# A change to a kernel

A Trainium2 kernel in raw Bass. Each change is traced through the code before it is run; then its result is given, and at the end why.

## The inputs

From the reference program:

~~~python
kernel_name = 'mk_cond_resid_d4_seqx_r4_a94a6c'
~~~

The reference program's inputs, by name, type and shape:

~~~text
x: float32 [4, 512, 256]
cond_8: float32 [4, 8]
L0_cond_skill_gate: float32 [8, 256, 1024]
L0_cond_skill_up: float32 [8, 256, 1024]
L0_cond_skill_down: float32 [8, 1024, 256]
L0_cond_shared_gate: float32 [256, 1024]
L0_cond_shared_up: float32 [256, 1024]
L0_cond_shared_down: float32 [1024, 256]
L1_cond_W_up: float32 [8, 512, 256]
L1_cond_b_up: float32 [8, 512]
L1_cond_W_gate: float32 [8, 512, 256]
L1_cond_b_gate: float32 [8, 512]
L1_cond_W_down: float32 [8, 256, 512]
L1_cond_b_down: float32 [8, 256]
L2_cond_weight: float32 [8, 256, 256]
L2_cond_mask: float32 [256, 256]
L2_cond_bias: float32 [256]
L3_cond_W_base: float32 [256, 256]
L3_cond_b_base: float32 [256]
L3_cond_As: float32 [8, 16, 256]
L3_cond_Bs: float32 [8, 256, 16]
~~~

## The kernel

This version passes the check below. Parts that the changes do not touch are left out, as marked.

~~~python
import numpy as np
import concourse.bass as bass
from concourse import mybir
from contextlib import ExitStack
F32 = mybir.dt.float32
F32R = mybir.dt.float32r
I32 = mybir.dt.int32
U32 = mybir.dt.uint32
ALU = mybir.AluOpType
ACT = mybir.ActivationFunctionType
AX = mybir.AxisListType
P = 128
B, S, D = 4, 512, 256
E = 8
# ... lines 15 to 17 left out
KD = D // P
NQ = S // P
MLP_CHUNKS = I0 // P
CH = 3 * MLP_CHUNKS
C1 = H1 // P
PIECES = CH // 2
RAW_SLOTS = 3
W_SLOTS = 4
KIND = 2 * 3
# ... lines 27 to 29 left out
HALF = S // 2
PREP_AT = {2: "route", 8: "bias"}
# ... lines 32 to 66 left out
def product_of(b, what):
    return ("out", "c", "ca").index(what) + 1 - first(b)
def half_slot(m):
    return slice(None), (m % 4) // 2, slice((m % 2) * HALF, (m % 2 + 1) * HALF)
def last_of_slot(m):
    return m - 3 if m >= 4 else m // 2 - 1
def raw_slot(p):
    return (p - 1) % RAW_SLOTS if p else RAW_SLOTS - 1
def raw_uses(b, p):
    s = raw_slot(p)
    per = sum(raw_slot(q) == s for q in range(1, PIECES))
    return per * b + sum(raw_slot(q) == s for q in range(1, p + 1))
def build(nc, t):
    ctx = ExitStack()
    with ctx:
        def sb(name, shape, dt=F32):
            return ctx.enter_context(nc.sbuf_tensor(name, shape, dt))
        def sem(name):
            return ctx.enter_context(nc.semaphore(name))
        raw = sb("raw", [P, RAW_SLOTS, KIND, 2 * P])
        w_hi = sb("w_hi", [P, W_SLOTS, KIND, P], F32R)
        w_lo = sb("w_lo", [P, W_SLOTS, KIND, P], F32R)
        res_hi = sb("res_hi", [P, 2, KIND, P], F32R)
        res_lo = sb("res_lo", [P, 2, KIND, P], F32R)
        early = sb("early", [P, B * NQ * D])
        x_nat = early[:, :].rearrange("p (b q d) -> p b q d", b=B, q=NQ)
        w2_raw = early[:, :].rearrange("p (g k d) -> p g (k d)", g=E, k=KD)
        x_hi = sb("x_hi", [P, KD, B * S], F32R)
        x_lo = sb("x_lo", [P, KD, B * S], F32R)
        xs = sb("xs", [P, KD, S])
        xs_hi = sb("xs_hi", [P, KD, S], F32R)
        xs_lo = sb("xs_lo", [P, KD, S], F32R)
        hid = sb("hid", [P, 2, S])
        hid_hi = sb("hid_hi", [P, 2, S], F32R)
        hid_lo = sb("hid_lo", [P, 2, S], F32R)
# ... lines 102 to 134 left out
        out_sb = sb("out_sb", [P, NQ, D])
# ... lines 136 to 139 left out
        ident = sb("ident", [P, P])
        ones = sb("ones", [B, P])
        logits = sb("logits", [B, E])
        top_l = sb("top_l", [B, 8])
        arg_l = sb("arg_l", [B, 8], U32)
        neg_max = sb("neg_max", [B, 1])
        expo = sb("expo", [B, E])
        zsum = sb("zsum", [B, 1])
# ... lines 148 to 155 left out
        wpart = sb("wpart", [B, 2])
        warm = hid[:, 0, 0:P]
        pick_diag = sb("pick_diag", [B, B, PICK])
        picks = sb("picks", [P, B, PICK])
        chosen = sb("chosen", [1, B * 3], I32)
        y_rows = sb("y_rows", [P, B])
        y_lora = sb("y_lora", [P, B])
        bias1_raw = sb("bias1_raw", [P, 2 * C1 + KD])
        bias1 = sb("bias1", [P, 2 * C1 + KD])
        spare = sb("spare", [P, 3])
        mine = sb("mine", [P, PICK])
        bias_dram = nc.dram_tensor("bias_rows", (B, D), F32, kind="Internal").ap()
        bank_a = [ctx.enter_context(nc.psum_tensor(f"bank_a{n}", [P, S], F32)) for n in range(2)]
        bank_b = [ctx.enter_context(nc.psum_tensor(f"bank_b{n}", [P, S], F32)) for n in range(2)]
        out0 = ctx.enter_context(nc.psum_tensor("out0", [P, KD, S], F32))
        tail = ctx.enter_context(nc.psum_tensor("tail", [P, KD, S], F32))
# ... lines 172 to 178 stand in the diff
        turn_in = sem("turn_in")
        y_in = sem("y_in")
        bias_rows_out = sem("bias_rows_out")
        bias_rows_in = sem("bias_rows_in")
        x_turn = sem("x_turn")
        l3_turn = sem("l3_turn")
        bias_row_ready = sem("bias_row_ready")
        l3_in = sem("l3_in")
        w1_in = sem("w1_in")
        bias1_in = sem("bias1_in")
        rows_moved = sem("rows_moved")
        last_stored = sem("last_stored")
        const_pool = sem("const_pool")
        const_dve = sem("const_dve")
        route_step = sem("route_step")
        exp_done = sem("exp_done")
# ... lines 195 to 198 left out
        a_ready = sem("a_ready")
        b_ready = sem("b_ready")
# ... lines 201 to 208 left out
        tail_ready = sem("tail_ready")
        tail_free = sem("tail_free")
# ... lines 211 to 213 left out
        x_hi_ready = sem("x_hi_ready")
# ... lines 215 to 227 left out
        x0_turned = sem("x0_turned")
        first_hi = sem("first_hi")
        first_lo = sem("first_lo")
        first_x_lo = sem("first_x_lo")
        first_in = sem("first_in")
        second_hi = sem("second_hi")
        second_lo = sem("second_lo")
        first_down_hi = sem("first_down_hi")
        bank0_done = sem("bank0_done")
        end_hi = sem("end_hi")
        end_f = sem("end_f")
        end_half1 = sem("end_half1")
        end_lo = sem("end_lo")
        end_rows = sem("end_rows")
        block = ctx.enter_context(nc.Block())
        def wait(eng, semaphore, value):
            if not (isinstance(value, int) and value <= 0):
# ... lines 245 to 250 stand in the diff
            s = (i - 2) % W_SLOTS
            return w_hi[:, s], w_lo[:, s]
        @block.sync
        def _(sp):
            def load_piece(p, after, gate, up, down):
                s, c = raw_slot(p), (2 * p) % MLP_CHUNKS
                if after is not None:
                    sp.wait_ge(split_lo, after)
                cols = slice(c * P, (c + 2) * P)
                for n, w in ((0, gate), (2, up)):
                    sp.dma_start(raw[:, s, n:n + 2, :],
                                 w.rearrange("(k p) i -> p k i", p=P)[:, :, cols]).then_inc(raw_in[s], 16)
                for c2 in range(2):
                    sp.dma_start(raw[:, s, 4:6, c2 * P:(c2 + 1) * P],
                                 down[(c + c2) * P:(c + c2 + 1) * P, :]
                                 .rearrange("p (j d) -> p j d", j=KD)).then_inc(raw_in[s], 16)
            shared = [t["L0_cond_shared_" + n] for n in ("gate", "up", "down")]
            skill = [t["L0_cond_skill_" + n] for n in ("gate", "up", "down")]
            def expert_pieces(b, n, between={}):
                e = sp.value_load(chosen[0:1, bass.ds(b * 3 + n, 1)], min_val=0, max_val=E - 1)
                rows = [w[bass.ds(e, 1)].rearrange("a r c -> (a r) c") for w in skill]
                for p in range(4 * (n + 1), 4 * (n + 2)):
                    if p % 4 in between:
                        between[p % 4]()
                    load_piece(p, splits_done(b, 2 * (p - RAW_SLOTS) + 1), *rows)
            def load_l1(e, raw1, name):
                w = t["L1_cond_" + name][bass.ds(e, 1)].rearrange("a (n j) (k q i) -> q j (a k) n i", j=32, q=4, i=32)
                for q in range(4):
                    sp.dma_start(raw1[32 * q:32 * (q + 1)].rearrange("j k (n i) -> j k n i", i=32), w[q])\
                        .then_inc(w1_in, 16)
            l1_weights = ((raw_gate1, "W_gate"), (raw_down1, "W_down"), (raw_up1, "W_up"))
            x_rows = t["x"].rearrange("b (q p) d -> b p q d", q=NQ)
            def load_x(b):
                blocks = t["x"][b].rearrange("(n j) (k q i) -> q j k n i", j=32, q=4, i=32)
# ... lines 285 to 298 stand in the diff
            load_piece(2, None, *shared)
            load_piece(3, splits_done(0, 1), *shared)
            for b in range(1, B):
                load_x(b)
            sp.wait_ge(chosen_ready, 1)
            expert_pieces(0, 0)
            free = ((l3_turn, 2),
                    (tail_free, PREPS.index("bias") + 1),
                    (l3_lo, 1))
            def load_first_l1(n):
                sp.wait_ge(*free[n])
                load_l1(sp.value_load(chosen[0:1, 2:3], min_val=0, max_val=E - 1), *l1_weights[n])
            expert_pieces(0, 1, {0: lambda: load_first_l1(0), 1: lambda: load_first_l1(1), 2: lambda: load_first_l1(2)})
            with sp.Fori(1, B) as b:
                for p in range(1, 4):
                    last = max(q for q in range(1, PIECES) if raw_slot(q) == raw_slot(p))
                    load_piece(p, splits_done(b - 1, 2 * last + 1), *shared)
                sp.wait_ge(turn_f, 3 * C1 * b)
                e = sp.value_load(chosen[0:1, bass.ds(b * 3 + 2, 1)], min_val=0, max_val=E - 1)
# ... lines 318 to 321 left out
            for h in range(2):
                sp.wait_ge(out_ready, 2 * (B - 1) + 1 + 2 * h)
                sp.dma_start(t["out"][B - 1].rearrange("(q p) d -> p q d", q=NQ)[:, 2 * h:2 * h + 2],
                             out_sb[:, 2 * h:2 * h + 2, :]).then_inc(last_stored, 16)
            sp.wait_ge(last_stored, 32)
        @block.gpsimd
        def _(pool):
            pool.dma_start(logits[:, :], t["cond_8"]).then_inc(cond_in, 16)
            nc.gpsimd.memset(ident[:, :], 0.0).then_inc(const_pool, 1)
            pool.wait_ge(const_pool, 1)
            nc.gpsimd.affine_select(out=ident[:, :], in_=ident[:, :], compare_op=ALU.not_equal, fill=1.0, base=0,
# ... lines 333 to 336 left out
            for q in range(4):
                rows = slice(32 * q, 32 * (q + 1))
# ... lines 339 to 355 left out
            pool.wait_ge(tail_ready, PREPS.index("x") + 1)
# ... lines 357 to 360 left out
            def load_biases(b):
                e = pool.value_load(chosen[0:1, bass.ds(b * 3 + 2, 1)], min_val=0, max_val=E - 1)
                for n, name in enumerate(("b_up", "b_gate", "b_down")):
# ... lines 364 to 367 left out
            def store(b):
                pool.wait_ge(out_ready, 2 * (b + 1))
                pool.dma_start(t["out"][bass.ds(b, 1)].rearrange("a (q p) d -> p (a q) d", q=NQ),
# ... lines 371 to 384 left out
        def _(act):
            def split(b, i):
                p = i // 2
                act.wait_ge(raw_in[raw_slot(p)], 64 * raw_uses(b, p))
                if i - W_SLOTS >= 2:
                    wait(act, down_done, hiddens_before(b) + hidden_of(b, i - W_SLOTS) + 1)
                elif not first(b):
                    last = max(c for c in range(CH) if c >= 2 and (c - i) % W_SLOTS == 0)
                    act.wait_ge(down_done, hiddens_before(b) - CH + last + 1)
                nc.scalar.activation(split_slots(i)[0], raw[:, raw_slot(p), :, (i % 2) * P:(i % 2 + 1) * P],
                                     ACT.Copy).then_inc(split_hi, 1)
            def activate(b, n, func, bias=None):
                act.wait_ge(a_ready, hiddens_before(b) + n + 1)
                wait(act, hid_lo_ready, hiddens_before(b) + n - 1)
                kw = {} if bias is None else {"bias": bias}
                nc.scalar.activation(hid[:, n % 2], bank_a[n % 2][:, :], func, **kw).then_inc(act_ready, 1)
            def hidden_hi(b, n):
                act.wait_ge(hid_ready, hiddens_before(b) + n + 1)
                wait(act, down_done, hiddens_before(b) + n - 1)
                nc.scalar.activation(hid_hi[:, n % 2], hid[:, n % 2], ACT.Copy).then_inc(hid_hi_ready, 1)
            def prep_hi(what):
                if what == "bias":
                    act.wait_ge(l3_in, 48)
                    nc.scalar.activation(a3_hi[:, :], a3, ACT.Copy).then_inc(l3_hi, 1)
                    act.wait_ge(l3_f, 1)
                    nc.scalar.activation(b3_y_hi[:, :], b3_y, ACT.Copy).then_inc(l3_hi, 1)
            def later_x_hi(b):
                act.wait_ge(x_turn, b)
                nc.scalar.activation(x_hi[:, :, b * S:(b + 1) * S], x_turned[b].rearrange("p (k s) -> p k s", k=KD), ACT.Copy)\
                    .then_inc(x_hi_ready, 1)
            def turn_chunk_hi(b, c):
                act.wait_ge(turn_f, 3 * (C1 * b + c + 1))
                nc.scalar.activation(w1_hi[:, c].rearrange("p n m -> p (n m)"), turned_w, ACT.Copy).then_inc(turn_hi, 1)
# ... lines 418 to 423 left out
            def weights_split_hi(hi, whole, ready):
                act.wait_ge(*ready)
                nc.scalar.activation(hi[:, :], whole, ACT.Copy).then_inc(weights_hi, 1)
            def residual_hi(b, stage):
                for k in range(KD):
                    act.wait_ge(xs_ready, 4 * (b - 1) + 2 * stage + k + 1)
                    nc.scalar.activation(xs_hi[:, k], xs[:, k], ACT.Copy).then_inc(xs_hi_ready, 1)
            def second_half_highs(stage):
                for k in range(KD):
                    act.wait_ge(end_f, KD * (2 * stage + 1) + k + 1)
                    nc.scalar.activation(xs_hi[:, k, HALF:S], xs[:, k, HALF:S], ACT.Copy).then_inc(end_half1, 1)
            def last_l1():
                act.wait_ge(bias1_staged, B)
                nc.scalar.activation(spare[:, 0:1], bias1[:, 0:1], ACT.Silu)
                for m in range(2 * C1):
                    slot = half_slot(m)
                    act.wait_ge(a_ready, hiddens_before(B) + m + 1)
                    act.wait_ge(hid_lo_ready, hiddens_before(B) + last_of_slot(m))
                    nc.scalar.activation(hid[slot], bank_a[m % 2][:, 0:HALF], ACT.Silu,
                                         bias=bias1[:, m % C1:m % C1 + 1]).then_inc(act_ready, 1)
# ... lines 444 to 447 left out
                    nc.scalar.activation(hid_hi[slot], hid[slot], ACT.Copy).then_inc(hid_hi_ready, 1)
            def batch(b, with_tail):
                for i in range(CH):
# ... lines 451 to 460 left out
                    if first(b) and i in X_HI_AT:
                        later_x_hi(X_HI_AT[i])
                    if with_tail:
                        if i == 0:
                            residual_hi(b, 0)
                        if i == L1_AFTER:
                            l1_chunks(b, n + 1)
                        if i == X2_AT:
                            residual_hi(b, 1)
                    if i == C_AT:
                        weights_split_hi(c3_hi, c3[:, :], (weights_f, b + 1))
                    if i == CA_AT:
                        weights_split_hi(ca_hi, tail[:, 1, :], (tail_ready, tails_before(b) + product_of(b, "ca")))
                    if i == A_SPLIT_AT:
                        weights_split_hi(a2_hi, a2[:, :], (a2_step, A_STEPS * (b + 1)))
                    if turned(i - 1) is not None:
# ... lines 477 to 490 stand in the diff
                batch(b, True)
            last_l1()
            second_half_highs(1)
        @block.vector
        def _(dve):
            def split(b, i):
                dve.wait_ge(split_hi, highs_done(b, i))
                hi, lo = split_slots(i)
                nc.vector.tensor_tensor(lo, raw[:, raw_slot(i // 2), :, (i % 2) * P:(i % 2 + 1) * P],
                                        hi.bitcast(F32), ALU.subtract).then_inc(split_lo, 1)
            def hidden(b, n, weight=None, bias=None):
                dve.wait_ge(act_ready, hiddens_before(b) + n + 1)
                dve.wait_ge(b_ready, hiddens_before(b) + n + 1)
                tile, bank = hid[:, n % 2], bank_b[n % 2][:, :]
                if bias is not None:
                    ins = nc.vector.scalar_tensor_tensor(tile, bank, bias, tile, ALU.add, ALU.mult)
                elif weight is not None:
                    ins = nc.vector.scalar_tensor_tensor(tile, bank, weight, tile, ALU.mult, ALU.mult)
                else:
                    ins = nc.vector.tensor_tensor(tile, bank, tile, ALU.mult)
                ins.then_inc(hid_ready, 1)
            def hidden_lo(b, n):
                dve.wait_ge(hid_hi_ready, hiddens_before(b) + n + 1)
                nc.vector.tensor_tensor(hid_lo[:, n % 2], hid[:, n % 2], hid_hi[:, n % 2].bitcast(F32),
                                        ALU.subtract).then_inc(hid_lo_ready, 1)
            def turn_chunk(b, c):
# ... lines 517 to 519 left out
                for n, block in enumerate((raw_up1[:, :, c * P:(c + 1) * P], raw_gate1[:, :, c * P:(c + 1) * P],
# ... lines 521 to 523 left out
            def turn_chunk_lo(b, c):
                dve.wait_ge(turn_f, 3 * (C1 * b + c + 1))
                dve.wait_ge(turn_hi, C1 * b + c + 1)
                hi, lo = (w[:, c].rearrange("p n m -> p (n m)") for w in (w1_hi, w1_lo))
                nc.vector.tensor_tensor(lo, turned_w, hi.bitcast(F32), ALU.subtract).then_inc(turn_lo, 1)
            def l1_chunks(b, n0):
                for c in range(C1):
                    if c == 0:
                        dve.wait_ge(bias1_staged, b)
                    hidden(b, n0 + c, bias=bias1[:, C1 + c:C1 + c + 1])
# ... lines 534 to 540 left out
            def a2_steps(b, i):
# ... lines 542 to 547 left out
                elif n < E:
                    ins = nc.vector.scalar_tensor_tensor(a2[:, :], w2_raw[:, n, :], mine[:, 5 + n:6 + n], a2[:, :],
                                                         ALU.mult, ALU.add)
                elif n == E:
                    ins = nc.vector.tensor_tensor(a2[:, :], a2[:, :], mask_nat[:, :], ALU.mult)
                else:
                    for k in range(KD):
                        block_k = a2[:, k * D + k * P:k * D + (k + 1) * P]
                        ins = nc.vector.tensor_tensor(block_k, block_k, ident[:, :], ALU.add)
# ... lines 557 to 559 left out
            def c3_sum(b):
                dve.wait_ge(tail_ready, tails_before(b) + product_of(b, "c"))
                nc.vector.tensor_tensor(c3[:, :], tail[:, 0, :], base_t[:, :, :].rearrange("p k d -> p (k d)"), ALU.add)\
                    .then_inc(weights_f, 1)
            def weights_split_lo(b, n, hi, lo, whole):
                dve.wait_ge(weights_hi, 3 * b + n)
                nc.vector.tensor_tensor(lo[:, :], whole, hi[:, :].bitcast(F32), ALU.subtract).then_inc(weights_lo, 1)
            def residual_lo(b, stage):
                for k in range(KD):
                    dve.wait_ge(xs_hi_ready, 4 * (b - 1) + 2 * stage + k + 1)
                    nc.vector.tensor_tensor(xs_lo[:, k], xs[:, k], xs_hi[:, k].bitcast(F32), ALU.subtract)\
                        .then_inc(xs_lo_ready, 1)
            def x_sum(b):
                for k in range(KD):
                    cols = batch_cols(b)
                    nc.vector.tensor_tensor(xs[:, k], x_lo[:, k, cols].bitcast(F32), x_hi[:, k, cols].bitcast(F32),
# ... lines 576 to 582 left out
            def x2(b, n_last):
                dve.wait_ge(down_done, hiddens_before(b) + n_last + 1)
                for k in range(KD):
                    nc.vector.scalar_tensor_tensor(xs[:, k], tail[:, k, :], bias1[:, 2 * C1 + k:2 * C1 + k + 1],
                                                   xs[:, k], ALU.add, ALU.add).then_inc(xs_ready, 1)
                residual_lo(b, 1)
            def output_rows(b, q, tiles, sums):
                row = bias_all[:, bass.ds(b - 1, 1)].broadcast_to([P, tiles, D])
                nc.vector.tensor_tensor(out_sb[:, q:q + tiles], sums.rearrange("p (q d) -> p q d", q=tiles), row,
                                        ALU.add).then_inc(out_ready, 1)
            def output(b):
                dve.wait_ge(bias_rows_in, 16)
                dve.wait_ge(tail_ready, tails_before(b) + product_of(b, "out"))
                dve.wait_ge(rows_moved, 16 * b)
                for h in range(2):
                    output_rows(b, 2 * h, 2, tail[:, h, :])
            def half(tensor, k, h):
                return tensor[:, k, h * HALF:(h + 1) * HALF]
# ... lines 601 to 605 left out
            def end_highs(stage, products, done):
                for k in range(KD):
                    dve.wait_ge(*done[k])
                    end_sum(stage, 0, k, products, half(xs_hi, k, 0)).then_inc(end_hi, 1)
            def end_floats(stage, h, products, done=None):
                for k in range(KD):
                    if done:
                        dve.wait_ge(*done[k])
                    end_sum(stage, h, k, products, half(xs, k, h)).then_inc(end_f, 1)
            def end_lows(stage, h):
                for k in range(KD):
# ... lines 617 to 621 left out
                    nc.vector.tensor_tensor(half(xs_lo, k, h), half(xs, k, h), half(xs_hi, k, h).bitcast(F32),
                                            ALU.subtract).then_inc(end_lo, 1)
            def last_tail():
                first_down = ((down_done, hiddens_before(B) + C1),) * 2
                meanwhile = {0: lambda: end_floats(0, 1, out0), 1: lambda: end_lows(0, 1),
                             5: lambda: end_highs(1, tail, first_down), 6: lambda: end_lows(1, 0)}
                for m in range(2 * C1):
                    slot, c = half_slot(m), m % C1
                    dve.wait_ge(act_ready, hiddens_before(B) + m + 1)
                    dve.wait_ge(b_ready, hiddens_before(B) + m + 1)
                    nc.vector.scalar_tensor_tensor(hid[slot], bank_b[m % 2][:, 0:HALF], bias1[:, C1 + c:C1 + c + 1],
# ... lines 633 to 636 left out
                    nc.vector.tensor_tensor(hid_lo[slot], hid[slot], hid_hi[slot].bitcast(F32), ALU.subtract)\
                        .then_inc(hid_lo_ready, 1)
                    if m == C1 + 1:
                        end_floats(1, 0, tail)
# ... lines 641 to 643 left out
                for n, (q, tiles, sums) in enumerate(((0, 2, bank_a[0][:, :]), (2, 1, bank_a[1][:, 0:D]),
                                                      (3, 1, bank_b[1][:, 0:D]))):
                    dve.wait_ge(end_rows, n + 1)
                    output_rows(B, q, tiles, sums)
# ... lines 648 to 652 left out
            def prep(what):
                dve.wait_ge(tail_ready, PREPS.index(what) + 1)
                if what == "route":
                    sums = tail[:, 0, 0:B * PICK]
                    nc.vector.tensor_copy(chosen[0:1, :].rearrange("p (b n) -> p b n", n=3),
                                          sums[0:1, :].rearrange("p (b n) -> p b n", n=PICK)[:, :, 2:5])\
                        .then_inc(chosen_ready, 1)
                    ins = nc.vector.tensor_copy(picks[:, :, :].rearrange("p b n -> p (b n)"), sums)
                else:
                    dve.wait_ge(rows_moved, 16)
                    nc.vector.tensor_tensor(bias_row[:, :], tail[0:B, 0, 0:D], bias3_b[:, :], ALU.add)\
                        .then_inc(bias_row_ready, 1)
                    dve.wait_ge(l3_hi, 1)
                    ins = nc.vector.tensor_tensor(a3_lo[:, :], a3, a3_hi[:, :].bitcast(F32), ALU.subtract)
                ins.then_inc(tail_free, 1)
            def x_turn_blocks(b):
                dve.wait_ge(x_in[b], 64)
                nc.vector.transpose(x_turned[b], early[:, b * NQ * D:(b + 1) * NQ * D]).then_inc(x_turn, 1)
            def later_x_lo(b):
                dve.wait_ge(x_turn, b)
                dve.wait_ge(x_hi_ready, KD + b)
                cols = slice(b * S, (b + 1) * S)
                nc.vector.tensor_tensor(x_lo[:, :, cols], x_turned[b].rearrange("p (k s) -> p k s", k=KD),
                                        x_hi[:, :, cols].bitcast(F32), ALU.subtract).then_inc(x_lo_ready, 1)
            def l3_turn_blocks():
# ... lines 678 to 683 left out
                for k in range(KD):
                    block_k = base_t[:, k, k * P:(k + 1) * P]
                    nc.vector.tensor_tensor(block_k, block_k, ident[:, :], ALU.add)
                dve.wait_ge(l3_in, 48)
                chain(nc.vector.tensor_tensor_reduce(out=u3_work, in0=a3, in1=bias2_rows, scale=1.0,
                                                     scalar=0.0, op0=ALU.mult, op1=ALU.add, accum_out=u3[:, :]))
# ... lines 690 to 696 left out
            def l3_operand_lo():
                dve.wait_ge(l3_hi, 2)
                nc.vector.tensor_tensor(b3_y_lo[:, :], b3_y, b3_y_hi[:, :].bitcast(F32), ALU.subtract).then_inc(l3_lo, 1)
            route_steps = [0]
            def step(ins):
                route_steps[0] += 1
                ins.then_inc(route_step, 1)
                dve.wait_ge(route_step, route_steps[0])
            def route_maximum():
                dve.wait_ge(cond_in, 16)
                step(nc.vector.max(top_l[:, :], logits[:, :]))
                step(nc.vector.max_index(arg_l[:, :], top_l[:, :], logits[:, :]))
                step(nc.vector.tensor_scalar(neg_max[:, :], top_l[:, 0:1], -1.0, None, ALU.mult))
            def route_top2():
                dve.wait_ge(exp_done, 1)
                step(nc.vector.reciprocal(zrec[:, :], zsum[:, :]))
                step(nc.vector.tensor_scalar(prob[:, :], expo[:, :], zrec[:, 0:1], None, ALU.mult))
# ... lines 714 to 716 left out
            def route_shares():
# ... lines 718 to 722 left out
                nc.vector.tensor_copy(pick[:, 5:PICK], logits[:, :])
# ... lines 724 to 726 left out
                step(nc.vector.tensor_tensor(pick_diag[:, :, :], pick[:, :].unsqueeze(1).broadcast_to([B, B, PICK]),
                                             ident[0:B, 0:B].unsqueeze(2).broadcast_to([B, B, PICK]), ALU.mult))
                assert route_steps[0] == ROUTE_STEPS, route_steps
            def batch(b, with_tail):
                for i in range(CH):
# ... lines 732 to 746 left out
                    if first(b) and i in PREP_AT:
                        prep(PREP_AT[i])
                        if PREP_AT[i] == "route":
                            dve.wait_ge(tail_free, PREPS.index("route") + 1)
# ... lines 751 to 761 left out
                    if with_tail:
                        if i == 0:
                            x1(b)
                            weights_split_lo(b - 1, 3, ca_hi, ca_lo, tail[:, 1, :])
# ... lines 766 to 775 left out
                        weights_split_lo(b, 1, c3_hi, c3_lo, c3[:, :])
                    if A_FROM <= i <= A_FROM + E + 1:
                        a2_steps(b, i)
                    if i == A_SPLIT_AT:
                        weights_split_lo(b, 2, a2_hi, a2_lo, a2[:, :])
                    if turned(i) is not None:
                        turn_chunk(b, turned(i))
                    if turned(i - 1) is not None:
                        turn_chunk_lo(b, turned(i - 1))
                    if i == XSUM_AT:
                        x_sum(b)
            nc.vector.memset(warm, 0.0).then_inc(warm_ready, 1)
            nc.vector.memset(ones[:, :], 1.0).then_inc(const_dve, 1)
            def first_down_parts(c):
                part = raw[:, raw_slot(0), 4:6, c * P:(c + 1) * P]
                dve.wait_ge(first_down_in[c], 16)
                nc.vector.tensor_copy(res_hi[:, c, 4:6], part).then_inc(first_down_hi, 1)
# ... lines 793 to 816 stand in the diff
                batch(b, True)
            stage_bias1(B)
            dve.wait_ge(xsum_ready, 2 * B)
            end_highs(0, out0, ((bank0_done, 1), (down_done, hiddens_before(B))))
            end_floats(0, 0, out0)
            end_lows(0, 0)
            weights_split_lo(B - 1, 3, ca_hi, ca_lo, tail[:, 1, :])
            dve.wait_ge(bias1_staged, B)
            last_tail()
        @block.tensor
        def _(pe):
            def product(out, w_hi_, w_lo_, v_hi, v_lo, start, stop):
                nc.tensor.matmul(out, w_hi_, v_hi, start=start, stop=False)
                nc.tensor.matmul(out, w_hi_, v_lo, start=False, stop=False)
                return nc.tensor.matmul(out, w_lo_, v_hi, start=False, stop=stop)
            def gate_up(b, pair, weights, v_hi, v_lo):
                hi, lo = weights
                wait_pair_free(b, pair)
                for bank, n, done in ((bank_a, 0, a_ready), (bank_b, 2, b_ready)):
                    for k in range(KD):
                        ins = product(bank[pair % 2][:, :], hi[:, n + k], lo[:, n + k], v_hi(k), v_lo(k), k == 0, k == KD - 1)
                    ins.then_inc(done, 1)
            def down(b, n, weights, banks, start, stop):
                hi, lo = weights
                pe.wait_ge(hid_hi_ready, hiddens_before(b) + n + 1)
                for j in range(KD):
                    nc.tensor.matmul(banks[:, j, :], hi[:, 4 + j], hid_hi[:, n % 2], start=start, stop=False)
                    nc.tensor.matmul(banks[:, j, :], lo[:, 4 + j], hid_hi[:, n % 2], start=False, stop=False)
                pe.wait_ge(hid_lo_ready, hiddens_before(b) + n + 1)
                for j in range(KD):
                    ins = nc.tensor.matmul(banks[:, j, :], hi[:, 4 + j], hid_lo[:, n % 2], start=False, stop=stop)
                ins.then_inc(down_done, 1)
            def wait_pair_free(b, pair):
# ... lines 850 to 870 stand in the diff
                if i >= 2:
                    pe.wait_ge(split_lo, splits_done(b, i))
                elif first(b):
                    pe.wait_ge(second_lo, 1)
                gate_up(b, hidden_of(b, i), split_slots(i),
                        lambda k: x_hi[:, k, batch_cols(b)], lambda k: x_lo[:, k, batch_cols(b)])
            def l0_down(b, i):
                if i == 0 and first(b):
                    pe.wait_ge(split_lo, 1)
                if i == 0 and not first(b):
                    pe.wait_ge(xs_ready, 4 * (b - 1) + 2)
                down(b, hidden_of(b, i), split_slots(i), out0, i == 0, i == CH - 1)
            def last_down(b):
                down(b, -1, split_slots(CH - 1), out0, False, True)
            def last_down_banks():
                hi, lo = split_slots(CH - 1)
                tile = (hiddens_before(B) - 1) % 2
                pe.wait_ge(hid_lo_ready, hiddens_before(B))
                for j, done in ((0, bank0_done), (1, down_done)):
                    product(out0[:, j, :], hi[:, 4 + j], lo[:, 4 + j], hid_hi[:, tile], hid_lo[:, tile], False, True)\
                        .then_inc(done, 1)
# ... lines 892 to 896 left out
            def l1_down(b, c, n):
                if c == 0:
                    pe.wait_ge(weights_lo, 3 * b)
                down(b, n, (w1_hi[:, c], w1_lo[:, c]), tail, c == 0, c == C1 - 1)
            def c_product(b):
                if first(b):
                    pe.wait_ge(tail_free, len(PREPS))
# ... lines 904 to 906 left out
                for k in range(KD):
                    rows, cols = slice(k * P, (k + 1) * P), bass.ds(b * D, D)
                    ins = product(tail[:, 0, k * D:(k + 1) * D], a3_hi[:, rows], a3_lo[:, rows],
                                  b3_y_hi[:, cols], b3_y_lo[:, cols], True, True)
                ins.then_inc(tail_ready, 1)
            def ca_product(b):
                pe.wait_ge(weights_lo, 3 * b + 2)
                for j in range(KD):
                    for k in range(KD):
                        rows = slice(k * D + j * P, k * D + (j + 1) * P)
                        cols = slice(k * D, (k + 1) * D)
                        ins = product(tail[:, 1, j * D:(j + 1) * D], a2_hi[:, rows], a2_lo[:, rows],
                                      c3_hi[:, cols], c3_lo[:, cols], k == 0, k == KD - 1)
                ins.then_inc(tail_ready, 1)
            def x4_tiles(tiles, bank_of):
                for q in tiles:
                    rows = slice(q * P, (q + 1) * P)
                    for k in range(KD):
                        cols = slice(k * D, (k + 1) * D)
                        ins = product(bank_of(q), xs_hi[:, k, rows], xs_lo[:, k, rows], ca_hi[:, cols], ca_lo[:, cols],
                                      k == 0, k == KD - 1)
                return ins
            def x4(b):
                pe.wait_ge(xs_lo_ready, 4 * (b - 1) + 4)
                x4_tiles(range(NQ), lambda q: tail[:, q // 2, (q % 2) * D:(q % 2 + 1) * D]).then_inc(tail_ready, 1)
            def last_tail():
                def first_halves():
                    items = ((0, 0), (0, 2), (1, 0), (1, 2))
                    place = lambda m, n: (bank_b if n else bank_a)[m][:, 0:HALF]
                    for k in range(KD):
                        pe.wait_ge(end_hi, k + 1)
                        for m, n in items:
                            if k == 0 and n == 0:
                                pe.wait_ge(hid_ready, hiddens_before(B) + m - 1)
                            nc.tensor.matmul(place(m, n), w1_hi[:, m, n + k], xs_hi[:, k, 0:HALF], start=k == 0, stop=False)
                            nc.tensor.matmul(place(m, n), w1_lo[:, m, n + k], xs_hi[:, k, 0:HALF], start=False, stop=False)
                    pe.wait_ge(end_lo, KD)
                    for m, n in items:
                        for k in range(KD):
                            ins = nc.tensor.matmul(place(m, n), w1_hi[:, m, n + k], xs_lo[:, k, 0:HALF],
                                                   start=False, stop=k == KD - 1)
                        ins.then_inc(b_ready if n else a_ready, 1)
                def gate_up_half(m):
                    h, c = m // C1, m % C1
                    cols = slice(h * HALF, (h + 1) * HALF)
                    pe.wait_ge(end_lo, KD * (h + 1))
                    for bank, n, done, left in ((bank_a, 0, a_ready, act_ready), (bank_b, 2, b_ready, hid_ready)):
                        pe.wait_ge(left, hiddens_before(B) + m - 1)
                        for k in range(KD):
                            ins = product(bank[m % 2][:, 0:HALF], w1_hi[:, c, n + k], w1_lo[:, c, n + k],
                                          xs_hi[:, k, cols], xs_lo[:, k, cols], k == 0, k == KD - 1)
                        ins.then_inc(done, 1)
                def down_half(m):
                    h, c = m // C1, m % C1
                    cols, slot = slice(h * HALF, (h + 1) * HALF), half_slot(m)
                    pe.wait_ge(hid_lo_ready, hiddens_before(B) + m + 1)
                    for j in range(KD):
                        ins = product((tail, out0)[h][:, j, cols], w1_hi[:, c, 4 + j], w1_lo[:, c, 4 + j],
# ... lines 965 to 968 left out
                def last_x4():
                    tiles = ((bank_a[1][:, 0:D], 2), (bank_b[1][:, 0:D], 3))
                    rows = lambda q: slice(q * P, (q + 1) * P)
                    for k in range(KD):
                        cols = slice(k * D, (k + 1) * D)
                        pe.wait_ge(end_half1, KD + k + 1)
                        for bank, q in tiles:
                            nc.tensor.matmul(bank, xs_hi[:, k, rows(q)], ca_hi[:, cols], start=k == 0, stop=False)
                            nc.tensor.matmul(bank, xs_hi[:, k, rows(q)], ca_lo[:, cols], start=False, stop=False)
                    pe.wait_ge(end_lo, 4 * KD)
                    for bank, q in tiles:
                        for k in range(KD):
                            ins = nc.tensor.matmul(bank, xs_lo[:, k, rows(q)], ca_hi[:, k * D:(k + 1) * D],
                                                   start=False, stop=k == KD - 1)
                        ins.then_inc(end_rows, 1)
                pe.wait_ge(turn_lo, C1 * B)
                first_halves()
                for m in range(2, 2 * C1):
                    gate_up_half(m)
                    if m == 2:
                        pe.wait_ge(weights_lo, 3 * B)
                    down_half(m - 2)
                down_half(2 * C1 - 2)
                pe.wait_ge(end_lo, 3 * KD)
                pe.wait_ge(hid_ready, hiddens_before(B) + 2 * C1 - 1)
                place = lambda q: bank_a[0][:, q * D:(q + 1) * D]
                x4_tiles((0,), place)
                down_half(2 * C1 - 1)
                x4_tiles((1,), place).then_inc(end_rows, 1)
                last_x4()
            def prep(what):
# ... lines 1000 to 1014 stand in the diff
                    pe.wait_ge(l3_turn, 3)
                    rows = tail[0:B, 0, 0:D]
                    nc.tensor.matmul(rows, u3_y[:, :], b3_t[:, :], start=True, stop=False)
                    for k in range(KD):
                        ins = nc.tensor.matmul(rows, bias2_m[:, k], base_t[:, k], start=False, stop=k == KD - 1)
                ins.then_inc(tail_ready, 1)
            def batch(b, with_tail):
                for i in range(CH):
                    l0_gate_up(b, i)
                    if first(b) and i in PREP_AT:
                        prep(PREP_AT[i])
                    if i == 0:
                        if with_tail:
                            last_down(b)
                    elif with_tail and i == X2_AT:
                        l1_down(b, C1 - 1, hidden_of(b, L1_AFTER) + C1)
# ... lines 1031 to 1035 left out
                            for c in range(C1):
                                l1_gate_up(b, c, n0 + 1 + c)
                                if c == 0:
                                    l0_down(b, i)
                                else:
                                    l1_down(b, c - 1, n0 + c)
                        if i == OUT_AT:
                            x4(b)
                    if i == C_AT:
                        c_product(b)
                    if i == CA_AT:
                        ca_product(b)
            def warm_up(times):
                for _ in range(times):
                    nc.tensor.matmul(out0[:, 0, 0:P], warm, warm, start=True, stop=True)
            pe.wait_ge(warm_ready, 1)
# ... lines 1052 to 1058 stand in the diff
            last_down_banks()
            last_tail()
INPUTS = ["x", "cond_8", "L0_cond_skill_gate", "L0_cond_skill_up", "L0_cond_skill_down", "L0_cond_shared_gate",
          "L0_cond_shared_up", "L0_cond_shared_down", "L1_cond_W_up", "L1_cond_b_up", "L1_cond_W_gate",
          "L1_cond_b_gate", "L1_cond_W_down", "L1_cond_b_down", "L2_cond_weight", "L2_cond_mask", "L2_cond_bias",
          "L3_cond_W_base", "L3_cond_b_base", "L3_cond_As", "L3_cond_Bs"]
def kernel(**inputs):
    import numpy as np
    import concourse.bacc as bacc
    from concourse import mybir
    from concourse.bass_utils import run_bass_kernel_spmd
    nc = bacc.Bacc("TRN2", target_bir_lowering=False, num_devices=1)
    arrays, tensors = {}, {}
    for name in INPUTS:
        a = np.ascontiguousarray(inputs[name])
        arrays[f"in_{name}"] = a
        tensors[name] = nc.dram_tensor(f"in_{name}", a.shape, mybir.dt.from_np(a.dtype), kind="ExternalInput").ap()
    tensors["out"] = nc.dram_tensor("out_x4", (B, S, D), mybir.dt.float32, kind="ExternalOutput").ap()
# ... lines 1077 to 1079 left out
~~~

## The check

Each version is built for the chip and then run in the instruction-level simulator with its race detector on. The run must end, and the outputs must be finite and agree with the reference within bounds. A version can fail by a data race, a semaphore race, a deadlock, NaN or inf, wrong values, a read of memory that it has not written, or a refusal by the build. The simulator fills memory that was never written with NaN and refuses most reads of bytes that still belong to an earlier tile.

## Change 1, to the kernel above

~~~diff
--- before.py
+++ after.py
@@ -172,7 +172,7 @@
         raw_in = [sem(f"raw_in{s}") for s in range(RAW_SLOTS)]
         second_in = sem("second_in")
         first_down_in = [sem(f"first_down_in{c}") for c in range(2)]
-        x0_in = [sem(f"x0_in{k}") for k in range(KD)]
+        x0_in = [sem(f"x0_in{h}") for h in range(2)]
         x_in = [None] + [sem(f"x_in{b}") for b in range(1, B)]
         cond_in = sem("cond_in")
         w2_in = sem("w2_in")
@@ -245,6 +245,8 @@
                 eng.wait_ge(semaphore, value)
         def batch_cols(b):
             return bass.ds(b * S, S)
+        def x0_half(h):
+            return tail[:, h, :].rearrange("p (k s) -> p k s", k=KD)
         def split_slots(i):
             if i < 2:
                 return res_hi[:, i], res_lo[:, i]
@@ -285,14 +287,14 @@
                 for q in range(4):
                     sp.dma_start(early[32 * q:32 * (q + 1), b * NQ * D:(b + 1) * NQ * D]
                                  .rearrange("j (k n i) -> j k n i", k=KD, i=32), blocks[q]).then_inc(x_in[b], 16)
-            for k in range(KD):
-                cols = slice(k * P, (k + 1) * P)
-                sp.dma_start(x_nat[:, 0, :, cols], x_rows[0][:, :, cols]).then_inc(x0_in[k], 16)
             for c in range(2):
-                cols = slice(c * P, (c + 1) * P)
+                cols, tiles = slice(c * P, (c + 1) * P), slice(2 * c, 2 * c + 2)
+                sp.dma_start(x_nat[:, 0, tiles], x_rows[0][:, tiles]).then_inc(x0_in[c], 16)
                 for n, w in ((0, shared[0]), (2, shared[1])):
                     sp.dma_start(raw[:, raw_slot(0), n:n + 2, cols],
                                  w.rearrange("(k p) i -> p k i", p=P)[:, :, cols]).then_inc((first_in, second_in)[c], 16)
+            for c in range(2):
+                cols = slice(c * P, (c + 1) * P)
                 sp.dma_start(raw[:, raw_slot(0), 4:6, cols], shared[2][cols, :].rearrange("p (j d) -> p j d", j=KD))\
                   .then_inc(first_down_in[c], 16)
             load_piece(1, None, *shared)
@@ -477,14 +479,14 @@
                         turn_chunk_hi(b, turned(i - 1))
             act.wait_ge(const_dve, 1)
             nc.scalar.activation(spare[0:B, 1:2], ones[:, 0:1], ACT.Exp)
-            for k, ready in ((0, x0_turned), (1, tail_ready)):
+            for h, ready in enumerate((x0_turned, tail_ready)):
                 act.wait_ge(ready, 1)
-                nc.scalar.activation(x_hi[:, k, 0:S], tail[:, k, :], ACT.Copy).then_inc(x_hi_ready, 1)
-            act.wait_ge(second_in, 32)
-            nc.scalar.activation(res_hi[:, 1, 0:4], raw[:, raw_slot(0), 0:4, P:2 * P], ACT.Copy).then_inc(second_hi, 1)
-            act.wait_ge(route_step, 3)
-            nc.scalar.activation(expo[:, :], logits[:, :], ACT.Exp, bias=neg_max[:, :],
-                                 accum_out=zsum[:, :]).then_inc(exp_done, 1)
+                cols = slice(h * HALF, (h + 1) * HALF)
+                nc.scalar.activation(x_hi[:, :, cols], x0_half(h), ACT.Copy).then_inc(x_hi_ready, 1)
+                if h == 0:
+                    act.wait_ge(route_step, 3)
+                    nc.scalar.activation(expo[:, :], logits[:, :], ACT.Exp, bias=neg_max[:, :],
+                                         accum_out=zsum[:, :]).then_inc(exp_done, 1)
             nc.scalar.activation(spare[0:B, 2:3], ones[:, 0:1], ACT.Gelu_apprx_tanh)
             batch(0, False)
             with act.Fori(1, B) as b:
@@ -793,24 +795,23 @@
                 dve.wait_ge(first_down_hi, c + 1)
                 nc.vector.tensor_tensor(res_lo[:, c, 4:6], part, res_hi[:, c, 4:6].bitcast(F32), ALU.subtract)\
                     .then_inc(split_lo, 1)
-            def first_parts(k):
-                part = raw[:, raw_slot(0), k:4:2, 0:P]
-                dve.wait_ge(first_in, 32)
-                nc.vector.tensor_copy(res_hi[:, 0, k:4:2], part).then_inc(first_hi, 1)
-                dve.wait_ge(first_hi, k + 1)
-                nc.vector.tensor_tensor(res_lo[:, 0, k:4:2], part, res_hi[:, 0, k:4:2].bitcast(F32), ALU.subtract)\
-                    .then_inc(first_lo, 1)
-            first_parts(0)
-            first_parts(1)
-            for k in range(KD):
-                dve.wait_ge(x_hi_ready, k + 1)
-                nc.vector.tensor_tensor(x_lo[:, k, 0:S], tail[:, k, :], x_hi[:, k, 0:S].bitcast(F32), ALU.subtract)\
-                    .then_inc(tail_free if k else first_x_lo, 1)
-                if k == 0:
-                    route_maximum()
-            dve.wait_ge(second_hi, 1)
-            nc.vector.tensor_tensor(res_lo[:, 1, 0:4], raw[:, raw_slot(0), 0:4, P:2 * P], res_hi[:, 1, 0:4].bitcast(F32), ALU.subtract)\
-                .then_inc(second_lo, 1)
+            def first_parts_hi(c, signal):
+                dve.wait_ge((first_in, second_in)[c], 32)
+                nc.vector.tensor_copy(res_hi[:, c, 0:4], raw[:, raw_slot(0), 0:4, c * P:(c + 1) * P]).then_inc(signal, 1)
+            def first_parts_lo(c, hi_signal, signal):
+                dve.wait_ge(hi_signal, 1)
+                nc.vector.tensor_tensor(res_lo[:, c, 0:4], raw[:, raw_slot(0), 0:4, c * P:(c + 1) * P],
+                                        res_hi[:, c, 0:4].bitcast(F32), ALU.subtract).then_inc(signal, 1)
+            first_parts_hi(0, first_hi)
+            route_maximum()
+            first_parts_lo(0, first_hi, first_lo)
+            for h in range(2):
+                cols = slice(h * HALF, (h + 1) * HALF)
+                dve.wait_ge(x_hi_ready, h + 1)
+                nc.vector.tensor_tensor(x_lo[:, :, cols], x0_half(h), x_hi[:, :, cols].bitcast(F32), ALU.subtract)\
+                    .then_inc(tail_free if h else first_x_lo, 1)
+            first_parts_hi(1, second_hi)
+            first_parts_lo(1, second_hi, second_lo)
             first_down_parts(0)
             batch(0, False)
             with dve.Fori(1, B) as b:
@@ -850,21 +851,35 @@
                 if pair >= 2 or not first(b):
                     pe.wait_ge(hid_ready, hiddens_before(b) + pair - 1)
             def first_gate_up():
-                (hi, lo), cols = split_slots(0), slice(0, S)
-                banks = ((bank_a[0][:, :], 0), (bank_b[0][:, :], 2))
-                for k in range(KD):
-                    pe.wait_ge(first_hi, k + 1)
-                    pe.wait_ge(x_hi_ready, k + 1)
-                    for bank, n in banks:
-                        nc.tensor.matmul(bank, hi[:, n + k], x_hi[:, k, cols], start=k == 0, stop=False)
-                    pe.wait_ge(first_lo, k + 1)
-                    for bank, n in banks:
-                        nc.tensor.matmul(bank, lo[:, n + k], x_hi[:, k, cols], start=False, stop=False)
-                    pe.wait_ge(tail_free if k else first_x_lo, 1)
-                    for (bank, n), done in zip(banks, (a_ready, b_ready)):
-                        ins = nc.tensor.matmul(bank, hi[:, n + k], x_lo[:, k, cols], start=False, stop=k == KD - 1)
-                        if k == KD - 1:
+                hi, lo = split_slots(0)
+                banks = ((bank_a[0], 0, a_ready), (bank_b[0], 2, b_ready))
+                pe.wait_ge(first_hi, 1)
+                for h in range(2):
+                    cols = slice(h * HALF, (h + 1) * HALF)
+                    pe.wait_ge(x_hi_ready, h + 1)
+                    for bank, n, done in banks:
+                        for k in range(KD):
+                            nc.tensor.matmul(bank[:, cols], hi[:, n + k], x_hi[:, k, cols], start=k == 0, stop=False)
+                    if h == 0:
+                        turn_x0(1).then_inc(tail_ready, 1)
+                        pe.wait_ge(first_lo, 1)
+                    for bank, n, done in banks:
+                        for k in range(KD):
+                            nc.tensor.matmul(bank[:, cols], lo[:, n + k], x_hi[:, k, cols], start=False, stop=False)
+                    pe.wait_ge(tail_free if h else first_x_lo, 1)
+                    for bank, n, done in banks:
+                        for k in range(KD):
+                            ins = nc.tensor.matmul(bank[:, cols], hi[:, n + k], x_lo[:, k, cols],
+                                                   start=False, stop=k == KD - 1)
+                        if h:
                             ins.then_inc(done, 1)
+            def turn_x0(h):
+                pe.wait_ge(x0_in[h], 16)
+                for k in range(KD):
+                    for q in (2 * h, 2 * h + 1):
+                        ins = nc.tensor.transpose(x0_half(h)[:, k, (q - 2 * h) * P:(q - 2 * h + 1) * P], x_nat[:, 0, q, k * P:(k + 1) * P],
+                                                  ident[:, :])
+                return ins
             def l0_gate_up(b, i):
                 if first(b) and i == 0:
                     return first_gate_up()
@@ -1000,15 +1015,7 @@
                 use = PREPS.index(what)
                 wait(pe, tail_free, use)
                 one = lambda out, lhs, rhs: nc.tensor.matmul(out, lhs, rhs, start=True, stop=True)
-                if what == "x":
-                    for k in range(KD):
-                        pe.wait_ge(x0_in[k], 16)
-                        for q in range(NQ):
-                            ins = nc.tensor.transpose(tail[:, k, q * P:(q + 1) * P], x_nat[:, 0, q, k * P:(k + 1) * P],
-                                                      ident[:, :])
-                        if k == 0:
-                            ins.then_inc(x0_turned, 1)
-                elif what == "route":
+                if what == "route":
                     pe.wait_ge(route_step, ROUTE_STEPS)
                     ins = one(tail[:, 0, 0:B * PICK], ones[:, :], pick_diag[:, :, :].rearrange("p b n -> p (b n)"))
                 else:
@@ -1052,7 +1059,7 @@
             warm_up(WARM)
             pe.wait_ge(const_pool, 2)
             pe.wait_ge(const_dve, 1)
-            prep("x")
+            turn_x0(0).then_inc(x0_turned, 1)
             batch(0, False)
             with pe.Fori(1, B) as b:
                 batch(b, True)
~~~

### Trace

1. Hunks, in order.
   - `x0_in`: still two semaphores, now one per token half.
   - New `x0_half(h)`: `tail[:, h, :]`, one 2 KiB bank, viewed as [128, 2, 256].
   - SP: batch 0 of x arrives by pairs of 128-row tiles, interleaved with the gate/up quarters. The two down loads move behind them.
   - ACT: two copies into `x_hi` by token half, with the Exp between them. The copy into `res_hi[:, 1, 0:4]` is gone.
   - DVE: `first_parts` is replaced by `first_parts_hi` and `first_parts_lo`, for c=0 and c=1. `route_maximum` comes earlier, and `x_lo` is written by half.
   - PE: `first_gate_up` goes by halves of `bank_a[0]`/`bank_b[0]`. `turn_x0` is new, and half 1 is turned inside `first_gate_up`.
   - `prep` loses "x", and `turn_x0(0)` replaces `prep("x")`.

2. Loads. For c=0, `x_nat[:, 0, 0:2]` is [128, 2, 256] and `x_rows[0][:, 0:2]` is [128, 2, 256]; c=1 covers tiles 2 and 3. Each `x0_in[c]` gets one DMA, so 16 means fully landed. `turn_x0(h)` waits `x0_in[h], 16` and reads q = 2h and 2h+1, exactly those tiles over both column blocks. `first_in` gets gate and up for columns 0:128, total 32. `second_in` gets the same for 128:256, total 32. Both waits are for 32, the full count, so no partial DMA completion can satisfy them. The down loads keep `first_down_in[c]`, 16 each. Their later position feeds only `first_down_parts`, which waits on them.

3. Shape of the turn. For h=0, k=0, q=0 the output is `x0_half(0)[:, 0, 0:128]`; q=1 gives 128:256. For h=1, q=2 gives (2-2)*128 = 0 and q=3 gives 128. So `x0_half(h)[p, k, s]` holds x[h*256+s, k*128+p]. ACT writes it to `x_hi[:, :, h*256:(h+1)*256]`, [128, 2, 256] on both sides. That is the layout `x_hi[:, k, token]` that every later matmul reads. Four fp32 transposes fill one bank on disjoint columns with nothing accumulated across them, so cleared bits do no harm.

4. Does the start flag in half 1 destroy half 0? PE order for `bank_a[0]`, h=0: hi·x_hi k=0 with start, k=1 without; lo·x_hi k=0,1; hi·x_lo k=0,1, stop at k=1. Only then does h=1 issue `start=k == 0` on columns 256:512. The Trainium skill's PSUM page says `first_mm` clears the written bits over the whole bank in the quadrants touched, but not the data. Half 0 gets no further matmul after its stop, so nothing there can overwrite a partial sum. Within h=0 the only other PE writes go to `bank_b[0]` and to tail bank 1. The same holds for `bank_b[0]`. The two groups in each bank are sequential. Each covers all six products for its columns, hi·hi, lo·hi and hi·lo over both k, so the values are complete.

5. When are the results announced? `if h: ins.then_inc(done, 1)` fires once per bank, on the last h=1 matmul. `a_ready` and `b_ready` reach 1, as `activate` and `hidden` expect with n=0. Matmuls complete in program order by the TensorE page, so half 0 is finished too. ACT and DVE do not touch these banks before that.

6. Tail bank 1 while bank 0 is in use. PE writes bank 1 in `turn_x0(1)` while DVE may read bank 0 for `x_lo` half 0. ACT copies from bank 1 after `tail_ready` 1, when DVE may still be on bank 0. These are different banks, hence no collision. DVE reads bank 1 only after `x_hi_ready` 2, after ACT's read. Bank 0: ACT reads after `x0_turned` 1, DVE after `x_hi_ready` 1.

7. Counts on `tail_ready` and `tail_free`. Formerly `prep("x")` ended with one `tail_ready` increment; now `turn_x0(1).then_inc(tail_ready, 1)` gives one. `tail_free` gets one increment from the h=1 subtract. Route waits `wait(pe, tail_free, use)`; the constant `PREPS` is left out, but the removed branch and `PREPS.index("x") + 1` went with a single use of each. Does reuse of bank 0 by route see half 0 read? `tail_free` 1 follows DVE's h=0 and h=1 subtracts in DVE's FIFO, and each waited for ACT's copy. That covers both banks.

8. Pool waits `tail_ready, PREPS.index("x") + 1`, then lines left out follow. If these overwrite `early`, the last read of `x_nat` batch 0 is `turn_x0(1)`, on whose last transpose the increment sits. `turn_x0(0)` precedes it on PE. The wait still protects all eight transposes.

9. `x_hi_ready` receives 2 increments before `later_x_hi`, so `KD + b` still matches. PE reads `x_hi` half h after h+1, and `x_lo` half 0 after `first_x_lo`, half 1 after `tail_free` 1. For i=1, `l0_gate_up` reads both whole, after those waits and `second_lo` 1.

10. Weights. `first_parts_hi(0, first_hi)` writes `res_hi[:, 0, 0:4]`, [128, 4, 128]. The low part waits `first_hi` 1 on the same engine, so the read-after-write that the VectorE page warns of is covered. PE waits `first_hi` 1 before hi and `first_lo` 1 before lo; the wait at h=0 serves h=1 too. For c=1, `second_hi` plays the same role on DVE, and PE waits `second_lo` 1 before it reads either part. The old `k + 1` = 2 waits on `first_hi`/`first_lo` are gone in the printed lines, so a count of 1 suffices.

11. Removed ACT wait on `second_in`: its copy went with it. Piece 3 later reuses raw slot 2 (`raw_slot(0)` = 2, `raw_slot(3)` = 2). SP waits `split_lo` for `splits_done(0, 1)`, increments made by `first_down_parts` after both `first_parts_lo` calls in DVE's queue. All reads of the old slot content are on DVE and earlier, hence ordered.

12. Could the queues form a cycle?
   - DVE: `first_in`, `cond_in`, `first_hi`, then `x_hi_ready` 1 and 2, then `second_in`.
   - ACT: `x0_turned`, `route_step` 3, `tail_ready` 1.
   - PE: `x0_in[0]`, `first_hi`, `x_hi_ready` 1, `x0_in[1]`, then `tail_ready` is raised, `first_lo`, `first_x_lo`, `x_hi_ready` 2, `tail_free` 1.

   `route_step` 3 needs only `cond_in` and DVE's first copy. `tail_ready` 1 needs `x_hi_ready` 1, which ACT raises before it waits for `route_step`. DVE's wait for `x_hi_ready` 2 comes after the route steps and `first_lo`. No cycle. `exp_done` is raised before ACT enters its batch.

13. Route order. The first three `step` calls still come first, so the Python counter gives 1, 2, 3. `neg_max` is written by step 3, and Exp reads it after `route_step` 3. Each step waits for itself.

14. Operand rules. The `x_lo` subtract has one PSUM input and one SBUF input, within VectorE's limit. The ACT copy has one PSUM input. Matmul outputs of 256 fp32 stay in one bank. `turn_x0` is defined after `first_gate_up` but before `batch(0, False)` calls it, so the name resolves. No buffer is added.

15. The riskiest access is the second `start=True` in a bank that already holds half 0. It is closed by `stop=k == KD - 1` of half 0 preceding it, with no later accumulation into those columns. The next risk is the mid-group turn into tail bank 1, closed by `act.wait_ge(ready, 1)` on `tail_ready` and `tail_free` from the h=1 subtract. No fault is found in the printed lines; the forecast is a pass. The remaining doubt is a left-out wait on a renumbered semaphore.

Verdict before the run: it passes the check (chance of passing: 93 in 100).

### Result

The version passed the check. It also gave the right result on a Trainium2 chip.

## Why change 1 passed

A near version failed with a data race:

~~~text
PsumBankConflict: PSUM bank conflict (core 0): PE WRITE(tail) and the earlier DVE READ(tail) both use PSUM bank 6, partitions 0-31, and nothing orders them: the earlier instruction is DVE instruction #8 and engine PE is only synchronized with DVE instructions through #3.
Prior Instruction I-1388 : DVE TensorTensor wait:S[x_hi_ready]>=1 out=[dt.float32r@x_lo_set:[[4096, 128], [2048, 2], [1, 256]]] in=[dt.float32@tail_set:[[1024, 128], [512, 2], [1, 256]], dt.float32@x_hi_set:[[4096, 128], [2048, 2], [1, 256]]] op=AluOpType.subtract  update:S[first_x_lo]++1
[cut]
~~~

From that version to this one:

~~~diff
--- before.py
+++ after.py
@@ -246,4 +246,6 @@
         def batch_cols(b):
             return bass.ds(b * S, S)
+        def x0_half(h):
+            return tail[:, h, :].rearrange("p (k s) -> p k s", k=KD)
         def split_slots(i):
             if i < 2:
@@ -481,5 +483,5 @@
                 act.wait_ge(ready, 1)
                 cols = slice(h * HALF, (h + 1) * HALF)
-                nc.scalar.activation(x_hi[:, :, cols], tail[:, :, cols], ACT.Copy).then_inc(x_hi_ready, 1)
+                nc.scalar.activation(x_hi[:, :, cols], x0_half(h), ACT.Copy).then_inc(x_hi_ready, 1)
                 if h == 0:
                     act.wait_ge(route_step, 3)
@@ -807,5 +809,5 @@
                 cols = slice(h * HALF, (h + 1) * HALF)
                 dve.wait_ge(x_hi_ready, h + 1)
-                nc.vector.tensor_tensor(x_lo[:, :, cols], tail[:, :, cols], x_hi[:, :, cols].bitcast(F32), ALU.subtract)\
+                nc.vector.tensor_tensor(x_lo[:, :, cols], x0_half(h), x_hi[:, :, cols].bitcast(F32), ALU.subtract)\
                     .then_inc(tail_free if h else first_x_lo, 1)
             first_parts_hi(1, second_hi)
@@ -876,5 +878,5 @@
                 for k in range(KD):
                     for q in (2 * h, 2 * h + 1):
-                        ins = nc.tensor.transpose(tail[:, k, q * P:(q + 1) * P], x_nat[:, 0, q, k * P:(k + 1) * P],
+                        ins = nc.tensor.transpose(x0_half(h)[:, k, (q - 2 * h) * P:(q - 2 * h + 1) * P], x_nat[:, 0, q, k * P:(k + 1) * P],
                                                   ident[:, :])
                 return ins
~~~

The tightest place is `turn_x0(1).then_inc(tail_ready, 1)`. PE issues it after `x_hi_ready` 1 but before its waits on `first_lo` and `first_x_lo`, so DVE may still be reading half 0 for `x_lo`. Nothing orders that write against that read. It is safe because `x0_half(h)` is `tail[:, h, :]`: half 0 fills one bank and half 1 the next.

The near version placed halves by column, `tail[:, k, q * P:(q + 1) * P]` and `tail[:, :, cols]`, so each half lay in both banks. Its DVE read, `[[1024, 128], [512, 2], [1, 256]]`, spans both banks of `tail`, and PE's write met it in bank 6. The columns differed, yet the bank was shared. The message says PE is synchronized with DVE only through #3. Counting from 1, that is two memsets and then the `res_hi` copy that raises `first_hi`. Three route steps (#4 to #6) and the `res_lo` subtract (#7) lead to the `x_lo` subtract, #8.

The deciding rule is that two engines must not be in the same bank and quadrant unordered, whatever the columns. The message and the Trainium skill's PSUM page agree on it. ACT's half 0 copy was safe in both versions, because PE waits for `x_hi_ready` 1.

The trace in hindsight. The forecast was right. Step 6 decided it: PE in bank 1 while DVE may be on bank 0, "different banks, hence no collision". One statement is false. Step 15 says the mid-group turn into tail bank 1 is "closed by `act.wait_ge(ready, 1)` on `tail_ready` and `tail_free`". Those order the readers of half 1 and the later reuse of `tail`; neither holds PE's write behind DVE's half 0 read. The bank split in `x0_half` closes the risk without ordering the two, as step 6 had found. Step 15 also ranks the second `start=True` above this place, although the near version broke here. Steps 7, 8 and 11 rest partly on left-out lines: `PREPS`, Pool's next lines, `splits_done` and the second `first_down_parts` call. The pass settles the doubt about a left-out wait for the simulator run, and the chip run gave the right result.

To carry over. When a PSUM tile is staged in halves so that TensorE fills one while VectorE still reads the other, check that the halves differ in bank, not only in columns, or that a wait orders the two.
